# A change to a kernel

A Trainium2 kernel in raw Bass. Each change is traced through the code before it is run; then its result is given, and at the end why.

## The inputs

From the reference program:

~~~python
kernel_name = 'mk_xattn_seq_d4_seqx_r8_bd66a8'
~~~

The reference program's inputs, by name, type and shape:

~~~text
x: float32 [2, 256, 256]
ctx_2048: float32 [2, 512, 256]
mask_BxS2_ik0: int32 [2, 512]
mask_BxS2_bf1: bool [2, 512]
L0_xattn_q_w: float32 [256, 256]
L0_xattn_q_b: float32 [256]
L0_xattn_kv_w: float32 [256, 512]
L0_xattn_kv_b: float32 [512]
L0_xattn_out_w: float32 [256, 256]
L0_xattn_out_b: float32 [256]
L0_xattn_postnorm_w: float32 [256]
L0_xattn_mlp_w1: float32 [256, 1024]
L0_xattn_mlp_b1: float32 [1024]
L0_xattn_mlp_w2: float32 [1024, 256]
L0_xattn_mlp_b2: float32 [256]
L1_xattn_ln1_scale: float32 [256]
L1_xattn_ln1_offset: float32 [256]
L1_xattn_wq1: float32 [256, 2048]
L1_xattn_bq1: float32 [2048]
L1_xattn_wk1: float32 [256, 2048]
L1_xattn_bk1: float32 [2048]
L1_xattn_wv1: float32 [256, 2048]
L1_xattn_bv1: float32 [2048]
L1_xattn_wo1: float32 [2048, 256]
L1_xattn_bo1: float32 [256]
L1_xattn_bias_k1: float32 [1, 1, 16, 128]
L1_xattn_bias_v1: float32 [1, 1, 16, 128]
L1_xattn_ln2_scale: float32 [256]
L1_xattn_ln2_offset: float32 [256]
L1_xattn_wq2: float32 [256, 2048]
L1_xattn_bq2: float32 [2048]
L1_xattn_wk2: float32 [256, 2048]
L1_xattn_bk2: float32 [2048]
L1_xattn_wv2: float32 [256, 2048]
L1_xattn_bv2: float32 [2048]
L1_xattn_wo2: float32 [2048, 256]
L1_xattn_bo2: float32 [256]
L1_xattn_bias_k2: float32 [1, 1, 16, 128]
L1_xattn_bias_v2: float32 [1, 1, 16, 128]
L1_xattn_ln_mlp_scale: float32 [256]
L1_xattn_ln_mlp_offset: float32 [256]
L1_xattn_w_fc1: float32 [256, 1024]
L1_xattn_b_fc1: float32 [1024]
L1_xattn_w_fc2: float32 [1024, 256]
L1_xattn_b_fc2: float32 [256]
L2_xattn_Wq: float32 [256, 256]
L2_xattn_Wk: float32 [256, 256]
L2_xattn_Wv: float32 [256, 256]
L2_xattn_Wo: float32 [256, 256]
L2_xattn_ln_gamma: float32 [256]
L2_xattn_ln_beta: float32 [256]
L2_xattn_gate: float32 [1]
L3_xattn_ln1_w: float32 [256]
L3_xattn_ln1_b: float32 [256]
L3_xattn_q_w: float32 [256, 256]
L3_xattn_q_b: float32 [256]
L3_xattn_k_w: float32 [256, 256]
L3_xattn_k_b: float32 [256]
L3_xattn_v_w: float32 [256, 256]
L3_xattn_v_b: float32 [256]
L3_xattn_cproj_w: float32 [256, 256]
L3_xattn_cproj_b: float32 [256]
L3_xattn_ln2_w: float32 [256]
L3_xattn_ln2_b: float32 [256]
L3_xattn_fc_w: float32 [256, 1024]
L3_xattn_fc_b: float32 [1024]
L3_xattn_proj_w: float32 [1024, 256]
L3_xattn_proj_b: float32 [256]
~~~

## The kernel

This version passes the check below. Parts that the changes do not touch are left out, as marked.

~~~python
from contextlib import ExitStack
import numpy as np
import concourse.bass as bass
from concourse import mybir
F32 = mybir.dt.float32
F32R = mybir.dt.float32r
I32 = mybir.dt.int32
U8 = mybir.dt.uint8
ALU = mybir.AluOpType
ACT = mybir.ActivationFunctionType
AX = mybir.AxisListType
P = 128
B = 2
Q = 256
S = 512
D = 256
KT = D // P
ROWS = B * Q
RT = ROWS // P
CT = B * S // P
H = 16
DN = D // H
DW = 128
# ... lines 24 to 28 left out
def raw(ap):
    return ap.bitcast(F32)
class Ring:
    def __init__(self, banks, sem, name, regular):
        self.banks = banks
        self.n = len(banks)
        self.full = sem(f"{name}_full")
        self.hi_done = sem(f"{name}_hi_done")
        self.free = [sem(f"{name}_free{i}") for i in range(self.n)]
# ... lines 38 to 43 left out
    def wait_evacuated(self, engine, job, late=0):
        engine.wait_ge(self.free[job % self.n], job // self.n + 1 + late)
# ... lines 46 to 56 left out
        self.engine, self.done, self.count = engine, done, 0
# ... lines 58 to 61 left out
def row_statistics(nc, link, rows, tiles, stats, moments, shifted, eps, centred):
    for t in range(tiles):
        last = nc.vector.bn_stats(stats[:, t, :], rows[:, t, :])
# ... lines 65 to 67 left out
        last = nc.vector.bn_aggr(moments[:, t, :], stats[:, t, :])
# ... lines 69 to 75 left out
class Phase:
# ... lines 77 to 86 left out
    def sb(self, name, shape, dt=F32):
        return self.ctx.enter_context(self.nc.sbuf_tensor(f"{self.name}_{name}", shape, dt))
    def hilo(self, name, shape):
        return self.sb(name + "_hi", shape, F32R), self.sb(name + "_lo", shape, F32R)
    def psum(self, n):
        return [self.ctx.enter_context(self.nc.psum_tensor(f"{self.name}_bank{i}", [P, 512], F32)) for i in range(n)]
    def sem(self, name):
        self.sems.append(self.nc.alloc_semaphore(f"{self.name}_{name}"))
        return self.sems[-1]
    def ring(self, banks, regular=False):
        return Ring(banks, self.sem, "ring", regular)
    def block(self):
        return self.ctx.enter_context(self.nc.Block())
def transpose_context(nc, io, keep):
    with Phase(nc, "prep") as ph:
        ctx_rows = ph.sb("ctx_rows", [P, CT, D])
        ring = ph.ring(ph.psum(4))
        loaded, cleared, ident_ready = ph.sem("loaded"), ph.sem("cleared"), ph.sem("ident_ready")
        block = ph.block()
        jobs = [(keep["ctxT"], ctx_rows, kt, 4 * g) for kt in range(KT) for g in range(CT // 4)]
        jobs += [(keep["latT"], keep["x"], kt, 0) for kt in range(KT)]
        @block.sync
        def _(sp):
            sp.dma_start(ctx_rows[:, :, :], io["ctx_2048"].rearrange("b (t p) d -> p (b t) d", p=P)).then_inc(loaded, 16)
            sp.dma_start(keep["x"][:, :, :], io["x"].rearrange("b (t p) d -> p (b t) d", p=P)).then_inc(loaded, 16)
        @block.gpsimd
        def _(pool):
            nc.gpsimd.memset(keep["ident"][:, :], 0.0).then_inc(cleared, 1)
            pool.wait_ge(cleared, 1)
            nc.gpsimd.affine_select(out=keep["ident"][:, :], in_=keep["ident"][:, :], compare_op=ALU.not_equal, fill=1.0,
                                    base=0, pattern=[[-1, P]], channel_multiplier=1).then_inc(ident_ready, 1)
        @block.tensor
        def _(pe):
            pe.wait_ge(loaded, 32)
            pe.wait_ge(ident_ready, 1)
            for job, (_, rows, kt, t0) in enumerate(jobs):
                ring.wait_bank(pe, job)
                for t in range(4):
                    last = nc.tensor.transpose(ring.bank(job)[:, t * P:(t + 1) * P],
                                               rows[:, t0 + t, kt * P:(kt + 1) * P], keep["ident"][:, :])
                last.then_inc(ring.full, 1)
        @block.scalar
        def _(act):
            for job, (to, _, kt, t0) in enumerate(jobs):
                act.wait_ge(ring.full, job + 1)
                nc.scalar.copy(to[0][:, kt, t0 * P:t0 * P + 512], ring.bank(job)[:, :]).then_inc(ring.hi_done, 1)
        @block.vector
        def _(dve):
            for job, (to, _, kt, t0) in enumerate(jobs):
                dve.wait_ge(ring.hi_done, job + 1)
                nc.vector.tensor_tensor(to[1][:, kt, t0 * P:t0 * P + 512], ring.bank(job)[:, :],
                                        raw(to[0][:, kt, t0 * P:t0 * P + 512]), ALU.subtract).then_inc(ring.freed_by(job), 1)
def narrow_attention(nc, io, keep, cfg):
    name, nk, queries, sources = cfg["name"], cfg["nk"], cfg["queries"], cfg["keys"]
    nkt = nk // P
# ... lines 142 to 176 stand in the diff
        k0 = len(q_jobs)
        v0 = k0 + len(k_jobs)
        u0 = v0 + len(v_jobs)
        tj = 2 * nkt // 4
        HEADS = units * 4
        def key_source(part, kt, b, c0, n):
            src, per = (sources[0], S) if c0 < S else (sources[1], extra)
            at = b * per + (c0 if c0 < S else c0 - S)
            return src[part][:, kt, at:at + n]
        order = []
        for g in range(HEADS + 1):
            unit, j = divmod(g, 4)
            if g:
                order += [("T", g - 1, c) for c in range(tj)]
            if j == 2 and unit >= 1:
                order.insert(len(order) - tj, ("V", unit - 1, 0))
        order.append(("V", units - 1, 0))
        job_of = {what: u0 + i for i, what in enumerate(order)}
        o0 = u0 + len(order)
        by_act = lambda g, c: (c + (g if tj % 2 else 0)) % 2 == 0
        unit_copies = lambda unit: [job_of["T", 4 * unit + j, c] for j in range(4) for c in range(tj)]
        @block.sync
        def _(sp):
            for i in range(5):
                sp.dma_start(stage[:, i, :], io[cfg["w"]][:, i, :]).then_inc(loaded[i], 16)
                if i == 0:
                    sp.dma_start(bias[:, :], io[cfg["bias"]]).then_inc(small_loaded, 16)
# ... lines 204 to 242 stand in the diff
                                        ALU.mult, ALU.mult).then_inc(normed, 1)
        @block.tensor
        def _(pe):
            for job, (mt,) in enumerate(q_jobs):
                pe.wait_ge(w_lo, 1)
                ring.wait_bank(pe, job)
                for kt in range(KT):
                    last = product3(nc, ring.bank(job)[:, :], [t[:, kt, mt * P:(mt + 1) * P] for t in wq],
                                    [t[:, kt, :] for t in queries], kt == 0, kt == KT - 1)
                last.then_inc(ring.full, 1)
            for i, (mt, b, c0, n) in enumerate(k_jobs):
                job = k0 + i
                pe.wait_ge(w_lo, 2)
                ring.wait_bank(pe, job)
                for kt in range(KT):
                    last = product3(nc, ring.bank(job)[:, 0:n], [t[:, kt, mt * P:(mt + 1) * P] for t in wk],
                                    [key_source(part, kt, b, c0, n) for part in range(2)], kt == 0, kt == KT - 1)
                last.then_inc(ring.full, 1)
            for i, (b, t0) in enumerate(v_jobs):
                job = v0 + i
                pe.wait_ge(w_lo, 3)
                ring.wait_bank(pe, job)
                for t in range(2):
                    for kt in range(KT):
                        last = product3(nc, ring.bank(job)[:, t * D:(t + 1) * D],
                                        [key_source(part, kt, b, (t0 + t) * P, P) for part in range(2)],
                                        [t_[:, kt, :] for t_ in wv], kt == 0, kt == KT - 1)
                last.then_inc(ring.full, 1)
            def transpose_head(g):
                pe.wait_ge(normed, 2 * g + 2)
                for c in range(tj):
                    job = job_of["T", g, c]
                    ring.wait_bank(pe, job)
                    for i in range(4):
                        qt, kt = divmod(4 * c + i, nkt)
                        last = nc.tensor.transpose(ring.bank(job)[:, i * P:(i + 1) * P],
                                                   probs[:, (2 * g + qt) % 4, kt * P:(kt + 1) * P], keep["ident"][:, :])
                    last.then_inc(ring.full, 1)
            def product_v(unit):
                job = job_of["V", unit, 0]
                ring.wait_bank(pe, job)
                b, quad = divmod(unit, quads)
                for back in range(ring.n):
                    ring.wait_evacuated(pe, unit_copies(unit)[-1 - back])
# ... lines 287 to 293 stand in the diff
                last.then_inc(ring.full, 1)
# ... lines 295 to 310 stand in the diff
                if g:
                    transpose_head(g - 1)
            product_v(units - 1)
            ring.wait_evacuated(pe, job_of["V", units - 1, 0])
            pe.wait_ge(w_lo, 5)
            for t in range(RT):
                job = o0 + t
                ring.wait_bank(pe, job)
                for quad in range(quads):
                    last = product3(nc, ring.bank(job)[:, 0:D], [x[:, quad, t * P:(t + 1) * P] for x in attended],
                                    [x[:, quad, :] for x in wo], quad == 0, quad == quads - 1)
                last.then_inc(ring.full, 1)
        @block.scalar
        def _(act):
# ... lines 325 to 331 stand in the diff
            act.wait_ge(bias_ready, 1)
            for job in range(len(q_jobs)):
                act.wait_ge(ring.full, job + 1)
                nc.scalar.activation(qT[0][:, job, :], ring.bank(job)[:, :], ACT.Identity,
                                     bias=bias[:, job:job + 1]).then_inc(ring.hi_done, 1)
            for i, (mt, b, c0, n) in enumerate(k_jobs):
                job = k0 + i
# ... lines 339 to 345 stand in the diff
                for t in range(2):
                    last = nc.scalar.copy(v[:, b * nkt + t0 + t, :].rearrange("p (h d) -> p h d", h=H)[:, :, 0:DN],
                                          ring.bank(job)[:, t * D:(t + 1) * D].rearrange("p (h d) -> p h d", h=H))
                last.then_inc(ring.freed_by(job), 1)
            def evacuate(g):
                unit, j = divmod(g, 4)
                if j == 2 and unit >= 1:
                    high_v(unit - 1)
                for c in range(tj):
# ... lines 355 to 361 stand in the diff
                b, quad = divmod(unit, quads)
                act.wait_ge(ring.full, job + 1)
                nc.scalar.activation(attended[0][:, quad, b * Q:(b + 1) * Q], ring.bank(job)[:, 0:Q], ACT.Identity,
                                     bias=bias[:, 4 + quad:5 + quad]).then_inc(ring.hi_done, 1)
            for g in range(HEADS + 1):
                if g < HEADS:
                    for qt in range(2):
                        m = 2 * g + qt
                        act.wait_ge(max_done, m + 1)
                        if m >= 4:
                            act.wait_ge(ring.full, job_of["T", m // 2 - 2, tj - 1] + 1)
                        nc.scalar.activation(probs[:, m % 4, :], scores[m % 2][:, 0:nk], ACT.Exp,
                                             bias=neg_max[:, m % 4:m % 4 + 1],
                                             accum_out=row_sum[:, m % 4:m % 4 + 1]).then_inc(exp_done, 1)
                if g:
                    evacuate(g)
            high_v(units - 1)
        @block.vector
        def _(dve):
            link = Chain(dve, dve_done)
            dve.wait_ge(loaded[0], 16)
# ... lines 383 to 391 stand in the diff
            dve.wait_ge(bias_ready, 1)
            def low(job, nth, out, col, n):
                dve.wait_ge(ring.hi_done, nth + 1)
                nc.vector.scalar_tensor_tensor(out[1], ring.bank(job)[:, 0:n], bias[:, col:col + 1], raw(out[0]),
                                               ALU.add, ALU.subtract).then_inc(ring.freed_by(job), 1)
            for job in range(len(q_jobs)):
                low(job, job, [t[:, job, :] for t in qT], job, 512)
            for i, (mt, b, c0, n) in enumerate(k_jobs):
                low(k0 + i, k0 + i, [t[:, mt, b * nk + c0:b * nk + c0 + n] for t in kT], 2 + mt, n)
            def low_v(unit):
                b, quad = divmod(unit, quads)
                low(job_of["V", unit, 0], v0 + unit, [t[:, quad, b * Q:(b + 1) * Q] for t in attended], 4 + quad, Q)
            for g in range(HEADS + 1):
                if g < HEADS:
                    for m in (2 * g, 2 * g + 1):
                        dve.wait_ge(scores_full, m + 1)
                        nc.vector.tensor_reduce(neg_max[:, m % 4:m % 4 + 1], scores[m % 2][:, 0:nk], AX.X, ALU.max,
                                                negate=True).then_inc(max_done, 1)
                if g % 4 == 2 and g > 4:
                    low_v(g // 4 - 1)
                if g:
                    for c in range(tj):
# ... lines 414 to 420 stand in the diff
                        dve.wait_ge(exp_done, m + 1)
                        if m >= 4:
                            dve.wait_ge(normed, m - 3)
                        nc.vector.reciprocal(inverse[:, m % 4:m % 4 + 1],
                                             row_sum[:, m % 4:m % 4 + 1]).then_inc(inverse_done, 1)
            low_v(units - 1)
            if cfg["gated"]:
                dve.wait_ge(gate_ready, 1)
            for t in range(RT):
                last = nc.vector.tensor_tensor(keep["x"][:, t, :] if cfg["in_place"] else keep["sum"][:, t, :],
                                               keep["x"][:, t, :], out_bias[:, :], ALU.add)
            link(last)
            for t in range(RT):
                job = o0 + t
                rows = (keep["x"] if cfg["in_place"] else keep["sum"])[:, t, :]
                dve.wait_ge(ring.full, job + 1)
                nc.vector.scalar_tensor_tensor(rows, ring.bank(job)[:, 0:D], gate[:, 0:1] if cfg["gated"] else 1.0, rows,
                                               ALU.mult, ALU.add).then_inc(ring.freed_by(job), 1)
def normalised_rows(nc, io, keep, name, lnp, out, eps, context=False):
    with Phase(nc, name) as ph:
        parts = NormParts(ph, lnp, CT if context else RT)
        rows = ph.sb("ctx_rows", [P, CT, D]) if context else keep["x"]
        rows_loaded = ph.sem("rows_loaded")
        ring = ph.ring(ph.psum(4))
        block = ph.block()
        @block.sync
        def _(sp):
            parts.load(sp, io)
            if context:
                sp.dma_start(rows[:, :, :], io["ctx_2048"].rearrange("b (t p) d -> p (b t) d", p=P)).then_inc(rows_loaded, 16)
        @block.gpsimd
        def _(pool):
            parts.root(nc, pool)
        @block.tensor
        def _(pe):
            parts.transpose(nc, pe, ring, keep)
        @block.scalar
        def _(act):
            parts.scale(nc, act, ring)
        @block.vector
        def _(dve):
# ... lines 462 to 464 left out
            parts.normalise(nc, dve, link, rows, eps, True)
            parts.split(nc, dve, link, ring, out)
class NormParts:
    def __init__(self, ph, lnp, tiles=RT):
        self.lnp, self.tiles = lnp, tiles
        self.normed = ph.sb("normed", [P, tiles, D])
        self.whole = ph.sb("whole", [P, KT, tiles * P])
# ... lines 472 to 474 left out
        self.cols_loaded, self.power_set = ph.sem("cols_loaded"), ph.sem("power_set")
        self.shifted_ready, self.rstd_ready, self.normed_ready = ph.sem("shifted_ready"), ph.sem("rstd_ready"), ph.sem("normed_ready")
        self.dve_done = ph.sem("dve_done")
        self.jobs = [(kt, 4 * g) for kt in range(KT) for g in range(tiles // 4)]
# ... lines 479 to 485 left out
    def normalise(self, nc, dve, link, rows, eps, centred):
        row_statistics(nc, link, rows, self.tiles, self.stats, self.moments, self.shifted, eps,
                       centred).then_inc(self.shifted_ready, 1)
        dve.wait_ge(self.rstd_ready, 1)
        for t in range(self.tiles):
            mean = self.moments[:, t, 0:1] if centred else 0.0
            last = nc.vector.tensor_scalar(self.normed[:, t, :], rows[:, t, :], mean, self.rstd[:, t:t + 1],
                                           ALU.subtract, ALU.mult)
        last.then_inc(self.normed_ready, 1)
    def transpose(self, nc, pe, ring, keep):
        pe.wait_ge(self.normed_ready, 1)
        for job, (kt, t0) in enumerate(self.jobs):
# ... lines 498 to 500 left out
            last.then_inc(ring.full, 1)
    def scale(self, nc, act, ring):
        act.wait_ge(self.cols_loaded, 16)
        for job, (kt, t0) in enumerate(self.jobs):
            act.wait_ge(ring.full, job + 1)
# ... lines 506 to 508 left out
    def split(self, nc, dve, link, ring, out):
        for job, (kt, t0) in enumerate(self.jobs):
# ... lines 511 to 513 left out
            nc.vector.tensor_tensor(lo, whole, raw(hi), ALU.subtract).then_inc(ring.freed_by(job), 1)
def mlp(nc, io, keep, cfg):
    with Phase(nc, cfg["name"]) as ph:
        parts = NormParts(ph, cfg["lnp"])
        stage = ph.sb("stage", [P, 8, 512])
        w = ph.hilo("w", [P, 8, 512])
        b1 = ph.sb("b1", [P, FT])
        b2 = ph.sb("b2", [P, D])
        hT = ph.hilo("hT", [P, KT, ROWS])
        activated = ph.sb("activated", [P, 2, ROWS])
        hidden = ph.hilo("hidden", [P, FT, ROWS])
        ring = ph.ring(ph.psum(4))
        loaded = [ph.sem(f"loaded{i}") for i in range(4)]
        small_loaded, w_hi, w_lo = ph.sem("small_loaded"), ph.sem("w_hi"), ph.sem("w_lo")
        stored = keep["stored"]
        block = ph.block()
        w1 = [t[:, 0:4, :].rearrange("p (k s) n -> p k (s n)", k=KT) for t in w]
        w2 = [t[:, 4:8, :].rearrange("p s (g n) -> p (s g) n", g=2) for t in w]
        rows = keep[cfg["rows"]]
        up0 = KT
        down0 = up0 + FT
        @block.sync
        def _(sp):
            parts.load(sp, io)
            for i in range(4):
                sp.dma_start(stage[:, 2 * i:2 * i + 2, :], io[cfg["w"]][:, 2 * i:2 * i + 2, :]).then_inc(loaded[i], 16)
            sp.dma_start(b1[:, :], io[cfg["b1"]]).then_inc(small_loaded, 16)
            sp.dma_start(b2[:, :], io[cfg["b2"]].partition_broadcast(P)).then_inc(small_loaded, 16)
            if cfg["out"] is not None:
# ... lines 543 to 550 left out
        def _(pe):
            parts.transpose(nc, pe, ring, keep)
            for m in range(FT):
# ... lines 554 to 557 left out
                pe.wait_ge(w_lo, 4)
                ring.wait_bank(pe, job)
                for kt in range(KT):
                    last = product3(nc, ring.bank(job)[:, :], [t[:, kt, m * P:(m + 1) * P] for t in w1],
                                    [t[:, kt, :] for t in hT], kt == 0, kt == KT - 1)
                last.then_inc(ring.full, 1)
            pe.wait_ge(w_lo, 8)
            for t in range(RT):
                job = down0 + t
                ring.wait_bank(pe, job)
                for f in range(FT):
                    if t == 0:
                        ring.wait_evacuated(pe, up0 + f)
                    last = product3(nc, ring.bank(job)[:, 0:D], [x[:, f, t * P:(t + 1) * P] for x in hidden],
                                    [x[:, f, :] for x in w2], f == 0, f == FT - 1)
                last.then_inc(ring.full, 1)
        @block.scalar
        def _(act):
            for i in range(8):
                act.wait_ge(loaded[i // 2], 16)
                nc.scalar.copy(w[0][:, i, :], stage[:, i, :]).then_inc(w_hi, 1)
            parts.scale(nc, act, ring)
            act.wait_ge(small_loaded, 32)
            for m in range(FT):
                job = up0 + m
                act.wait_ge(ring.full, job + 1)
                if m >= 2:
                    ring.wait_evacuated(act, job - 2)
                nc.scalar.activation(activated[:, m % 2, :], ring.bank(job)[:, :], cfg["gelu"],
                                     bias=b1[:, m:m + 1]).then_inc(ring.hi_done, 1)
        @block.vector
        def _(dve):
            link = Chain(dve, parts.dve_done)
            parts.normalise(nc, dve, link, rows, cfg["eps"], cfg["centred"])
            for i in range(8):
                dve.wait_ge(w_hi, i + 1)
                nc.vector.tensor_tensor(w[1][:, i, :], stage[:, i, :], raw(w[0][:, i, :]), ALU.subtract).then_inc(w_lo, 1)
# ... lines 595 to 600 left out
            for m in range(FT):
# ... lines 602 to 604 left out
                nc.vector.tensor_tensor(hidden[1][:, m, :], activated[:, m % 2, :], raw(hidden[0][:, m, :]),
                                        ALU.subtract).then_inc(ring.freed_by(job), 1)
            for t in range(RT):
                job = down0 + t
                dve.wait_ge(ring.full, job + 1)
                nc.vector.tensor_tensor(keep["x"][:, t, :], ring.bank(job)[:, 0:D], keep["x"][:, t, :],
                                        ALU.add).then_inc(ring.freed_by(job), 1)
def wide_prologue(nc, io, keep, cfg):
    name, i = cfg["name"], cfg["index"]
    with Phase(nc, name + "_pre") as ph:
        parts = NormParts(ph, f"L1_ln{i}p")
        wq = ph.sb("wq", [P, KT, H * DW])
        bias_k = ph.sb("bias_k", [P, H * DW])
        product = ph.sb("product", [P, KT, H * DW])
        folded = ph.sb("folded", [P, KT, H])
# ... lines 620 to 622 left out
        wo = ph.sb("wo", [P, H, D])
        ring = ph.ring(ph.psum(4))
        loaded, small_loaded, wo_loaded = ph.sem("loaded"), ph.sem("small_loaded"), ph.sem("wo_loaded")
        set_up, folded_ready, spread_ready = ph.sem("set_up"), ph.sem("folded_ready"), ph.sem("spread_ready")
        block = ph.block()
        @block.sync
        def _(sp):
# ... lines 630 to 632 left out
            sp.dma_start(wq[:, :, :], io[f"L1_wq{i}"].rearrange("(k p) n -> p k n", p=P)).then_inc(loaded, 16)
            sp.dma_start(wo[:, :, :], io[f"L1_wo{i}"].rearrange("(h p) n -> p h n", p=P)).then_inc(wo_loaded, 16)
# ... lines 635 to 640 left out
        def _(pe):
            pe.wait_ge(spread_ready, 1)
            pe.wait_ge(wo_loaded, 16)
            for h in range(H):
                last = nc.tensor.matmul(ring.bank(2)[0:H, 0:D], spread[:, h, :], wo[:, h, :], start=h == 0, stop=h == H - 1)
# ... lines 646 to 649 left out
            for t in range(RT):
                out = ring.bank(3)[:, t * H:(t + 1) * H]
                for kt in range(KT):
                    nc.tensor.matmul(out, parts.whole[:, kt, t * P:(t + 1) * P], folded[:, kt, :], start=kt == 0, stop=False)
                last = nc.tensor.matmul(out, ones[:, :], cols[:, 4, :], start=False, stop=True)
            last.then_inc(ring.full, 1)
        @block.scalar
        def _(act):
            parts.scale(nc, act, ring)
            act.wait_ge(ring.full, 3)
            nc.scalar.copy(keep["bias_values"][:, :], ring.bank(2)[0:H, 0:D]).then_inc(ring.freed_by(2), 1)
# ... lines 661 to 663 left out
        def _(dve):
# ... lines 665 to 668 left out
            nc.vector.tensor_tensor(spread[:, :, :].rearrange("p a b -> p (a b)")[:, 0:H * H:H + 1], cols[:, 3, :], cols[:, 2, :],
                                    ALU.subtract).then_inc(spread_ready, 1)
# ... lines 671 to 673 left out
            for kt in range(KT):
                link(nc.vector.tensor_tensor(product[:, kt, :], wq[:, kt, :], bias_k[:, :], ALU.mult))
            for kt in range(KT):
# ... lines 677 to 680 left out
def wide_attention(nc, io, keep, cfg):
    name, i = cfg["name"], cfg["index"]
    UN = 2 * B
    SK = S // P
# ... lines 685 to 688 left out
    with Phase(nc, name) as ph:
        stage = [ph.sb(f"stage{j}", [P, 2048]) for j in range(2)]
        w = [ph.hilo(f"w{j}", [P, 1536]) for j in range(2)]
        wo = [ph.hilo(f"wo{j}", [P, 2, D]) for j in range(2)]
        q = [ph.hilo(f"q{j}", [P, 2, ROWS]) for j in range(2)]
        k = [ph.hilo(f"k{j}", [P, 2, B * S]) for j in range(2)]
        v = [ph.hilo(f"v{j}", [P, CT, 2 * DW]) for j in range(2)]
        cols = ph.sb("cols", [P, 4, H])
        bk = ph.sb("bk", [P, H])
        out_bias = ph.sb("out_bias", [P, D])
        probs = ph.sb("probs", [P, 2, 2, S])
        probsT = [ph.hilo(f"probsT{j}", [P, 2 * SK * P]) for j in range(2)]
        attended = [ph.hilo(f"attended{j}", [P, Q]) for j in range(2)]
# ... lines 702 to 704 left out
        bias_probsT = ph.sb("bias_probsT", [H, ROWS])
        banks = ph.psum(4)
        scores = ph.ctx.enter_context(nc.psum_tensor(f"{name}_scores", [P, 2, S], F32))
        sums = ph.ctx.enter_context(nc.psum_tensor(f"{name}_sums", [P, RT, D], F32))
        ring = ph.ring(banks)
        loaded, small_loaded = [ph.sem(f"loaded{j}") for j in range(2)], ph.sem("small_loaded")
        pool_done, w_ready, wo_ready = ph.sem("pool_done"), ph.sem("w_ready"), ph.sem("wo_ready")
        cols_scaled, out_done, scores_full = ph.sem("cols_scaled"), ph.sem("out_done"), ph.sem("scores_full")
        max_done, exp_done, normed, dve_done = ph.sem("max_done"), ph.sem("exp_done"), ph.sem("normed"), ph.sem("dve_done")
        sums_full = ph.sem("sums_full")
# ... lines 715 to 720 left out
        for g in range(LAST + 2):
            p, u = divmod(g, UN)
            if g:
                for qt in range(2):
                    job_of["T", g - 1, qt] = n
# ... lines 726 to 734 left out
        def unit(g):
            p, u = divmod(g, UN)
            return p % 2, u // B, u % B, 2 * p + u // B
        @block.sync
        def _(sp):
            for p in range(PAIRS):
                if p >= 2:
                    sp.wait_ge(wo_ready, p - 1)
                sp.dma_start(stage[p % 2][:, :], io[f"L1_w{i}"][p]).then_inc(loaded[p % 2], 16)
# ... lines 744 to 748 left out
        def _(pool):
            link = Chain(pool, pool_done)
            for p in range(PAIRS):
                j = p % 2
                pool.wait_ge(loaded[j], 16 * (p // 2 + 1))
                link(nc.gpsimd.tensor_scalar(stage[j][:, 0:512], stage[j][:, 0:512], scale, 1.0, ALU.mult, ALU.mult))
                if p >= 2:
                    pool.wait_ge(ring.full, job_of[p - 2, PROJ[-1]] + 1)
                link(nc.gpsimd.tensor_scalar(w[j][0][:, :], stage[j][:, 0:1536], 1.0, 1.0, ALU.mult, ALU.mult))
                nc.gpsimd.tensor_tensor(w[j][1][:, :], stage[j][:, 0:1536], raw(w[j][0][:, :]), ALU.subtract).then_inc(w_ready, 1)
                if p >= 2:
                    pool.wait_ge(out_done, UN * (p - 1))
                part = stage[j][:, 1536:2048]
                link(nc.gpsimd.tensor_scalar(wo[j][0][:, :, :].rearrange("p h n -> p (h n)"), part, 1.0, 1.0, ALU.mult, ALU.mult))
                nc.gpsimd.tensor_tensor(wo[j][1][:, :, :].rearrange("p h n -> p (h n)"), part,
                                        raw(wo[j][0][:, :, :]).rearrange("p h n -> p (h n)"), ALU.subtract).then_inc(wo_ready, 1)
        @block.tensor
        def _(pe):
            def project(p, item):
                j, job = p % 2, job_of[p, item]
                wq, wk, wv = ([t[:, c * 512:(c + 1) * 512].rearrange("p (k n) -> p k n", k=KT) for t in w[j]] for c in range(3))
                ring.wait_bank(pe, job)
                for t in range(2 if item[0] == "v" else 1):
                    for kt in range(KT):
                        if item[0] == "q":
                            out = ring.bank(job)[:, :]
                            lhs, rhs = both(wq, np.s_[:, kt, item[1] * DW:(item[1] + 1) * DW]), both(keep["hT"], np.s_[:, kt, :])
                        elif item[0] == "k":
                            out = ring.bank(job)[:, :]
                            lhs = both(wk, np.s_[:, kt, item[1] * DW:(item[1] + 1) * DW])
                            rhs = both(keep["ctxT"], np.s_[:, kt, item[2] * S:(item[2] + 1) * S])
                        else:
                            out = ring.bank(job)[:, t * 2 * DW:(t + 1) * 2 * DW]
                            lhs = both(keep["ctxT"], np.s_[:, kt, (item[1] + t) * P:(item[1] + t + 1) * P])
                            rhs = both(wv, np.s_[:, kt, :])
                        last = product3(nc, out, lhs, rhs, kt == 0, kt == KT - 1)
                last.then_inc(ring.full, 1)
            def score(g):
                j, hh, b, h = unit(g)
                if g:
                    pe.wait_ge(exp_done, 3 * g - 1)
                for qt in range(2):
                    at = b * Q + qt * P
                    last = product3(nc, scores[:, qt, :], both(q[j], np.s_[:, hh, at:at + P]),
                                    both(k[j], np.s_[:, hh, b * S:(b + 1) * S]), True, True)
                last.then_inc(scores_full, 1)
            def transposes(g):
                for qt in range(2):
                    job = job_of["T", g, qt]
                    pe.wait_ge(normed, 2 * g + qt + 1)
                    ring.wait_bank(pe, job)
                    for kt in range(SK):
                        last = nc.tensor.transpose(ring.bank(job)[:, kt * P:(kt + 1) * P],
                                                   probs[:, g % 2, qt, kt * P:(kt + 1) * P], keep["ident"][:, :])
                    last.then_inc(ring.full, 1)
            def product_v(g):
                j, hh, b, h = unit(g)
# ... lines 806 to 809 left out
                for kt in range(SK):
                    weights = [t[:, :].rearrange("p (q k n) -> p q k n", q=2, k=SK)[:, :, kt, :] for t in probsT[g % 2]]
                    last = product3(nc, ring.bank(job)[:, 0:Q], both(v[j], np.s_[:, b * SK + kt, hh * DW:(hh + 1) * DW]),
                                    weights, kt == 0, kt == SK - 1)
                last.then_inc(ring.full, 1)
            def output(g):
                j, hh, b, h = unit(g)
                pe.wait_ge(wo_ready, g // UN + 1)
                ring.wait_evacuated(pe, job_of["V", g])
                for qt in range(2):
                    last = product3(nc, sums[:, b * 2 + qt, :], both(attended[g % 2], np.s_[:, qt * P:(qt + 1) * P]),
                                    both(wo[j], np.s_[:, hh, :]), h == 0 and qt == 0, False, loose=True)
# ... lines 822 to 825 left out
            for g in range(LAST + 2):
                p, u = divmod(g, UN)
# ... lines 828 to 850 left out
            last.then_inc(ring.full, 1)
# ... lines 852 to 856 left out
        def destination(p, item):
# ... lines 858 to 860 left out
            if item[0] == "k":
                return both(k[j], np.s_[:, item[1], item[2] * S:(item[2] + 1) * S])
# ... lines 863 to 868 left out
        def _(act):
            def high(job, out, column, n=512):
                act.wait_ge(ring.full, job + 1)
                source = ring.bank(job)[:, 0:n]
                if column is None:
                    nc.scalar.copy(out, source).then_inc(ring.hi_done, 1)
# ... lines 875 to 880 left out
            for g in range(LAST + 2):
                p, u = divmod(g, UN)
                if g:
                    for qt in range(2):
                        high(job_of["T", g - 1, qt], probsT[(g - 1) % 2][0][:, qt * 512:(qt + 1) * 512], None)
                if g <= LAST:
                    act.wait_ge(max_done, g + 1)
                    for qt in range(2):
                        nc.scalar.activation(probs[:, g % 2, qt, :], scores[:, qt, :], ACT.Exp, bias=neg_max[:, g % 2, qt:qt + 1],
                                             accum_out=row_sum[:, g % 2, qt:qt + 1]).then_inc(exp_done, 1)
# ... lines 891 to 894 left out
                if g:
                    j, hh, b, h = unit(g - 1)
                    high(job_of["V", g - 1], attended[(g - 1) % 2][0][:, :], cols[:, 2, h:h + 1], Q)
            job = job_of["bias"]
            act.wait_ge(ring.full, job + 1)
            nc.scalar.copy(bias_probsT[:, :], ring.bank(job)[0:H, :]).then_inc(ring.freed_by(job), 1)
        @block.vector
        def _(dve):
            link = Chain(dve, dve_done)
            highs = [0]
            def low(job, out, column, n=512):
# ... lines 906 to 908 left out
                if column is None:
                    nc.vector.tensor_tensor(out[1], source, raw(out[0]), ALU.subtract).then_inc(ring.freed_by(job), 1)
                else:
                    nc.vector.scalar_tensor_tensor(out[1], source, column, raw(out[0]), ALU.add,
                                                   ALU.subtract).then_inc(ring.freed_by(job), 1)
# ... lines 914 to 921 left out
            for g in range(LAST + 2):
                p, u = divmod(g, UN)
                s = g % 2
                if g <= LAST:
                    j, hh, b, h = unit(g)
                    dve.wait_ge(scores_full, g + 1)
                    link(nc.vector.tensor_reduce(top[:, :], scores[:, :, :], AX.X, ALU.max))
# ... lines 929 to 932 left out
                if g:
                    for qt in range(2):
                        low(job_of["T", g - 1, qt], [t[:, qt * 512:(qt + 1) * 512] for t in probsT[(g - 1) % 2]], None)
                if g <= LAST:
# ... lines 937 to 940 left out
                    for qt in range(2):
                        nc.vector.tensor_scalar(probs[:, s, qt, :], probs[:, s, qt, :], inverse[:, qt:qt + 1], None,
# ... lines 943 to 946 left out
                if g:
                    j, hh, b, h = unit(g - 1)
                    low(job_of["V", g - 1], both(attended[(g - 1) % 2], np.s_[:, :]), cols[:, 2, h:h + 1], Q)
# ... lines 950 to 952 left out
def program(nc, io):
    with ExitStack() as ctx:
        def sb(name, shape, dt=F32):
            return ctx.enter_context(nc.sbuf_tensor(name, shape, dt))
        keep = {"x": sb("x_rows", [P, RT, D]), "sum": sb("sum_rows", [P, RT, D]), "ident": sb("ident", [P, P]),
                "bias_scores": sb("bias_scores", [P, RT, H]), "neg_bias_scores": sb("neg_bias_scores", [P, RT, H]),
                "bias_values": sb("bias_values", [H, D])}
        for name, n in (("ctxT", B * S), ("latT", ROWS)):
            keep[name] = sb(name + "_hi", [P, KT, n], F32R), sb(name + "_lo", [P, KT, n], F32R)
# ... lines 962 to 964 left out
        narrow_attention(nc, io, keep, dict(
            name="L0a", nk=S + Q, queries=keep["latT"], keys=[keep["ctxT"], keep["latT"]], mask="mask_ik0", mask_dtype=I32,
            w="L0_w", bias="L0_bias", out_bias="L0_bo", gate="L2_gate", gated=False, scale=1.0 / DN, in_place=False))
        mlp(nc, io, keep, dict(name="L0m", rows="sum", lnp="L0_lnp", eps=1e-6, centred=False, w="L0_wm", b1="L0_b1", b2="L0_b2",
                               gelu=ACT.Gelu_apprx_tanh, out=None))
        for i in (1, 2):
            cfg = dict(name=f"L1a{i}", index=i)
            wide_prologue(nc, io, keep, cfg)
            wide_attention(nc, io, keep, cfg)
        mlp(nc, io, keep, dict(name="L1m", rows="x", lnp="L1_lnmp", eps=1e-5, centred=True, w="L1_wm", b1="L1_b1", b2="L1_b2",
# ... lines 975 to 988 left out
def plain_rows(nc, keep):
    with Phase(nc, "L2q") as ph:
        ring = ph.ring(ph.psum(4))
        block = ph.block()
        @block.tensor
        def _(pe):
            for kt in range(KT):
# ... lines 996 to 998 left out
                last.then_inc(ring.full, 1)
        @block.scalar
        def _(act):
            for kt in range(KT):
                act.wait_ge(ring.full, kt + 1)
                nc.scalar.copy(keep["hT"][0][:, kt, :], ring.bank(kt)[:, :]).then_inc(ring.hi_done, 1)
# ... lines 1005 to 1009 left out
def kernel(**inputs):
# ... lines 1011 to 1051 left out
    for n in (1, 2):
        wq, wk, wv, wo = (a[f"L1_xattn_w{m}{n}"] for m in "qkvo")
# ... lines 1054 to 1068 left out
~~~

## The check

Each version is built for the chip and then run in the instruction-level simulator with its race detector on. The run must end, and the outputs must be finite and agree with the reference within bounds. A version can fail by a data race, a semaphore race, a deadlock, NaN or inf, wrong values, a read of memory that it has not written, or a refusal by the build. The simulator fills memory that was never written with NaN and refuses most reads of bytes that still belong to an earlier tile. The race detector takes semaphore waits and drains, with what follows from them, as order. Queue order serves between TensorE's matmuls and transposes, except in the row-tile case below; on another engine it does not order a compute instruction's write after an earlier compute instruction's read, whatever the distance. It also counts as data races, when nothing orders them, two engines on one PSUM bank and 32-partition quadrant, reads included; two matmuls from different row tiles of one tiling mode into one bank and quadrant; and two Pool instructions in which different Q7 cores both read or both write the same 16 partitions, the cores being counted from each operand's start partition. A wait on an engine's compute instruction covers its earlier compute instructions. Most reads of SBUF or PSUM bytes last written under another tensor's name are refused, padding included.

## Change 1, to the kernel above

~~~diff
--- before.py
+++ after.py
@@ -142,35 +142,45 @@
     extra = nk - S
     quads = H // 4
     units = B * quads
+    OCTETS = B * KT
     with Phase(nc, name) as ph:
-        w = ph.hilo("w", [P, 5, 512])
+        w_qkv = ph.sb("w_qkv", [P, 2, 3, 512], F32R)
+        w_out = ph.sb("w_out", [P, 2, 2, 512], F32R)
         bias = ph.sb("bias", [P, 8])
         out_bias = ph.sb("out_bias", [P, D])
         gate = ph.sb("gate", [P, 1])
-        mask_raw = ph.sb("mask_raw", [1, B * S], cfg["mask_dtype"])
         mask_row = ph.sb("mask_row", [1, B, nk], F32R)
         qT = ph.hilo("qT", [P, KT, ROWS])
         kT = ph.hilo("kT", [P, KT, B * nk])
         v = ph.sb("v", [P, B * nkt, H * 32])
-        k_stack = [ph.sb(f"k_stack{i}", [P, 2, nk], F32R) for i in range(2)]
-        q_stack = [ph.sb(f"q_stack{i}", [P, 4, Q], F32R) for i in range(2)]
+        k_stack = [ph.sb("k_stack", [P, 4, nk], F32R),
+                   w_qkv[:, :, :, :].rearrange("p s i n -> p (s i n)")[:, 0:4 * nk].rearrange("p (t n) -> p t n", t=4)]
+        q_stack = [ph.sb(f"q_stack{i}", [P, 8, Q], F32R) for i in range(2)]
         probs = ph.sb("probs", [P, 4, nk])
-        probsT = ph.sb("probsT", [P, 6, 2 * nkt * P])
-        stage = probsT[:, :, :].rearrange("p s n -> p (s n)")[:, 0:5 * 512].rearrange("p (i n) -> p i n", i=5)
+        TSLOTS = 5
+        probsT = ph.sb("probsT", [P, TSLOTS, 2 * nkt * P])
+        flat = probsT[:, :, :].rearrange("p s n -> p (s n)")
+        stage = flat[:, 0:5 * 512].rearrange("p (i n) -> p i n", i=5)
+        mask_raw = flat[0:1, 5 * 512:5 * 512 + B * S].bitcast(cfg["mask_dtype"])[:, 0:B * S]
         neg_max, row_sum, inverse = ph.sb("neg_max", [P, 4]), ph.sb("row_sum", [P, 4]), ph.sb("inverse", [P, 4])
         attended = ph.hilo("attended", [P, quads, ROWS])
         banks = ph.psum(4)
         scores = [ph.ctx.enter_context(nc.psum_tensor(f"{name}_scores{i}", [P, 1024], F32)) for i in range(2)]
         ring = ph.ring(banks)
+        q_dram = nc.dram_tensor(f"{name}_q_dram", [2, D, ROWS], F32).ap()
+        k_dram = nc.dram_tensor(f"{name}_k_dram", [2, D, B * nk], F32).ap()
+        mask_dram = nc.dram_tensor(f"{name}_mask_dram", [1, B, nk], F32).ap()
+        written = [ph.sem(f"written{i}") for i in range(KT)]
         loaded, small_loaded = [ph.sem(f"loaded{i}") for i in range(5)], ph.sem("small_loaded")
         q_scaled, w_hi, w_lo = ph.sem("q_scaled"), ph.sem("w_hi"), ph.sem("w_lo")
-        zeroed, cleared, mask_ready, gate_ready, resid_ready = ph.sem("zeroed"), ph.sem("cleared"), ph.sem("mask_ready"), ph.sem("gate_ready"), ph.sem("resid_ready")
+        zeroed, padded, cleared, mask_ready, gate_ready, resid_ready = ph.sem("zeroed"), ph.sem("padded"), [ph.sem(f"cleared{i}") for i in range(2)], ph.sem("mask_ready"), ph.sem("gate_ready"), ph.sem("resid_ready")
         stack_loaded = [ph.sem(f"stack_loaded{i}") for i in range(2)]
         scores_full, max_done, exp_done = ph.sem("scores_full"), ph.sem("max_done"), ph.sem("exp_done")
         inverse_done, normed, dve_done, bias_ready = ph.sem("inverse_done"), ph.sem("normed"), ph.sem("dve_done"), ph.sem("bias_ready")
         block = ph.block()
-        wq, wk, wv = ([t[:, i, :].rearrange("p (k n) -> p k n", k=KT) for t in w] for i in range(3))
-        wo = [t[:, 3:5, :].rearrange("p s (g n) -> p (s g) n", g=2) for t in w]
+        w = [[w_qkv[:, part, i, :] if i < 3 else w_out[:, part, i - 3, :] for i in range(5)] for part in range(2)]
+        wq, wk, wv = ([w[part][i].rearrange("p (k n) -> p k n", k=KT) for part in range(2)] for i in range(3))
+        wo = [w_out[:, part, :, :].rearrange("p s (g n) -> p (s g) n", g=2) for part in range(2)]
         q_jobs = [(mt,) for mt in range(KT)]
         k_jobs = [(mt, b, c0, n) for mt in range(KT) for b in range(B) for c0, n in ([(0, S)] + ([(S, extra)] if extra else []))]
         v_jobs = [(b, 2 * i) for b in range(B) for i in range(nkt // 2)]
@@ -204,39 +214,48 @@
                     sp.dma_start(mask_raw[:, :], io[cfg["mask"]]).then_inc(small_loaded, 16)
                     sp.dma_start(gate[:, :], io[cfg["gate"]].partition_broadcast(P)).then_inc(small_loaded, 16)
                     sp.dma_start(out_bias[:, :], io[cfg["out_bias"]].partition_broadcast(P)).then_inc(small_loaded, 16)
-            sp.wait_ge(cleared, 4)
-            sp.wait_ge(mask_ready, 1)
-            ring.wait_evacuated(sp, v0 - 1)
-            if v0 >= 2:
-                ring.wait_evacuated(sp, v0 - 2)
-            for u in range(units):
-                b, quad = divmod(u, quads)
-                r = u % 2
-                if u >= 2:
-                    sp.wait_ge(scores_full, 8 * (u - 1))
-                for j in range(4):
-                    h = 4 * quad + j
-                    a, pt, src, kt = h % 2, j // 2, 16 * (h % 8), h // 8
+            for kt in range(KT):
+                ring.wait_evacuated(sp, kt)
+                k_last = k0 + (kt + 1) * len(k_jobs) // KT - 1
+                ring.wait_evacuated(sp, k_last)
+                for part in range(2):
+                    rows = slice(kt * P, (kt + 1) * P)
+                    sp.dma_start(q_dram[part, rows, :], raw(qT[part][:, kt, :])).then_inc(written[kt], 16)
+                    sp.dma_start(k_dram[part, rows, :], raw(kT[part][:, kt, :])).then_inc(written[kt], 16)
+                if kt == 0:
+                    sp.wait_ge(mask_ready, 1)
+                    sp.dma_start(mask_dram, raw(mask_row[:, :, :])).then_inc(written[kt], 16)
+            for o in range(OCTETS):
+                b, kt, r = o // KT, o % KT, o % 2
+                if b == 0:
+                    sp.wait_ge(written[kt], 64 if kt else 80)
+                sp.wait_ge(cleared[r], 3)
+                if o >= 2:
+                    sp.wait_ge(scores_full, 16 * (o - 1))
+                for a in range(2):
                     for c, (kp, qp) in enumerate(((0, 0), (0, 1), (1, 0))):
                         row = 64 * a + 16 * c
-                        sp.dma_start(raw(k_stack[r][row:row + 16, pt, :]),
-                                     raw(kT[kp][src:src + 16, kt, b * nk:(b + 1) * nk])).then_inc(stack_loaded[r], 16)
-                        sp.dma_start(raw(q_stack[r][row:row + 16, j, :]),
-                                     raw(qT[qp][src:src + 16, kt, b * Q:(b + 1) * Q])).then_inc(stack_loaded[r], 16)
+                        for to, of, at, n in ((k_stack[r][row:row + 16, :, :], k_dram[kp], b * nk, nk),
+                                              (q_stack[r][row:row + 16, a:8:2, :], q_dram[qp], b * Q, Q)):
+                            heads = of[kt * P:(kt + 1) * P, at:at + n].rearrange("(t a r) n -> a r t n", a=2, r=DN)[a]
+                            sp.dma_start(raw(to), heads).then_inc(stack_loaded[r], 16)
                     row = 64 * a + 48
-                    sp.dma_start(raw(k_stack[r][row:row + 1, pt, :]), raw(mask_row[0:1, b, :])).then_inc(stack_loaded[r], 16)
-        stack_dmas = 28
+                    sp.dma_start(raw(k_stack[r][row:row + 1, :, :]),
+                                 mask_dram[0:1, b:b + 1, :].broadcast_to([1, 4, nk])).then_inc(stack_loaded[r], 16)
+        stack_dmas = 14
         @block.gpsimd
         def _(pool):
+            nc.gpsimd.memset(raw(mask_row[:, :, :]), 0.0)
+            nc.gpsimd.memset(v[:, :, :], 0.0).then_inc(padded, 1)
             for r in range(2):
-                nc.gpsimd.memset(raw(k_stack[r][:, :, :]), 0.0)
                 nc.gpsimd.memset(raw(q_stack[r][:, :, :]), 0.0).then_inc(zeroed, 1)
-            nc.gpsimd.memset(raw(mask_row[:, :, :]), 0.0)
-            nc.gpsimd.memset(v[:, :, :], 0.0).then_inc(zeroed, 1)
-            pool.wait_ge(zeroed, 3)
-            for r in range(2):
+                pool.wait_ge(zeroed, r + 1)
                 for a in range(2):
-                    nc.gpsimd.memset(raw(q_stack[r][64 * a + 32:64 * a + 64, a:4:2, :]), 1.0).then_inc(cleared, 1)
+                    nc.gpsimd.memset(raw(q_stack[r][64 * a + 32:64 * a + 64, a:8:2, :]), 1.0).then_inc(cleared[r], 1)
+                pool.wait_ge(cleared[r], 2)
+                if r:
+                    pool.wait_ge(ring.full, u0)
+                nc.gpsimd.memset(raw(k_stack[r][:, :, :]), 0.0).then_inc(cleared[r], 1)
             for m in range(2 * HEADS):
                 pool.wait_ge(inverse_done, m + 1)
                 nc.gpsimd.tensor_scalar(probs[:, m % 4, :], probs[:, m % 4, :], inverse[:, m % 4:m % 4 + 1], 1.0,
@@ -287,7 +306,7 @@
                 for kt in range(nkt):
                     for j in range(4):
                         g = 4 * unit + j
-                        moving = probsT[:, g % 6, :].rearrange("p (t k n) -> p t k n", t=2, k=nkt)[:, :, kt, :]
+                        moving = probsT[:, g % TSLOTS, :].rearrange("p (t k n) -> p t k n", t=2, k=nkt)[:, :, kt, :]
                         last = nc.tensor.matmul(ring.bank(job)[32 * j:32 * j + 32, 0:Q],
                                                 v[:, b * nkt + kt, 32 * (4 * quad + j):32 * (4 * quad + j) + 32],
                                                 moving, start=kt == 0, stop=kt == nkt - 1)
@@ -295,16 +314,17 @@
             for g in range(HEADS + 1):
                 unit, j = divmod(g, 4)
                 if g < HEADS:
-                    r = unit % 2
-                    if j == 0:
-                        pe.wait_ge(stack_loaded[r], 16 * stack_dmas * (unit // 2 + 1))
+                    octet, e = divmod(g, 8)
+                    r = octet % 2
+                    if e == 0:
+                        pe.wait_ge(stack_loaded[r], 16 * stack_dmas * (octet // 2 + 1))
                     for qt in range(2):
                         m = 2 * g + qt
                         if m >= 2:
                             pe.wait_ge(exp_done, m - 1)
                         for c0, n in [(0, S)] + ([(S, extra)] if extra else []):
-                            last = nc.tensor.matmul(scores[m % 2][:, c0:c0 + n], q_stack[r][:, j, qt * P:(qt + 1) * P],
-                                                    k_stack[r][:, j // 2, c0:c0 + n], start=True, stop=True)
+                            last = nc.tensor.matmul(scores[m % 2][:, c0:c0 + n], q_stack[r][:, e, qt * P:(qt + 1) * P],
+                                                    k_stack[r][:, e // 2, c0:c0 + n], start=True, stop=True)
                         last.then_inc(scores_full, 1)
                 if j == 2 and unit >= 1:
                     product_v(unit - 1)
@@ -325,7 +345,7 @@
             act.wait_ge(q_scaled, 1)
             for i in range(5):
                 act.wait_ge(loaded[i], 16)
-                nc.scalar.copy(w[0][:, i, :], stage[:, i, :]).then_inc(w_hi, 1)
+                nc.scalar.copy(w[0][i], stage[:, i, :]).then_inc(w_hi, 1)
             act.wait_ge(small_loaded, 64)
             if cfg["gated"]:
                 nc.scalar.activation(gate[:, :], gate[:, :], ACT.Tanh).then_inc(gate_ready, 1)
@@ -339,7 +359,7 @@
                 act.wait_ge(ring.full, job + 1)
                 nc.scalar.activation(kT[0][:, mt, b * nk + c0:b * nk + c0 + n], ring.bank(job)[:, 0:n], ACT.Identity,
                                      bias=bias[:, 2 + mt:3 + mt]).then_inc(ring.hi_done, 1)
-            act.wait_ge(cleared, 4)
+            act.wait_ge(padded, 1)
             for i, (b, t0) in enumerate(v_jobs):
                 job = v0 + i
                 act.wait_ge(ring.full, job + 1)
@@ -355,7 +375,7 @@
                     if by_act(g - 1, c):
                         job = job_of["T", g - 1, c]
                         act.wait_ge(ring.full, job + 1)
-                        nc.scalar.copy(probsT[:, (g - 1) % 6, c * 512:(c + 1) * 512],
+                        nc.scalar.copy(probsT[:, (g - 1) % TSLOTS, c * 512:(c + 1) * 512],
                                        ring.bank(job)[:, :]).then_inc(ring.freed_by(job), 1)
             def high_v(unit):
                 job = job_of["V", unit, 0]
@@ -383,9 +403,9 @@
             nc.vector.tensor_scalar(stage[:, 0, :], stage[:, 0, :], cfg["scale"], None, ALU.mult).then_inc(q_scaled, 1)
             for i in range(5):
                 dve.wait_ge(w_hi, i + 1)
-                nc.vector.tensor_tensor(w[1][:, i, :], stage[:, i, :], raw(w[0][:, i, :]), ALU.subtract).then_inc(w_lo, 1)
+                nc.vector.tensor_tensor(w[1][i], stage[:, i, :], raw(w[0][i]), ALU.subtract).then_inc(w_lo, 1)
             dve.wait_ge(small_loaded, 64)
-            dve.wait_ge(cleared, 4)
+            dve.wait_ge(padded, 1)
             nc.vector.tensor_scalar(bias[:, 0:2], bias[:, 0:2], cfg["scale"], None, ALU.mult).then_inc(bias_ready, 1)
             nc.vector.tensor_scalar(mask_row[0:1, :, 0:S], mask_raw[0:1, :].rearrange("o (b s) -> o b s", b=B), 0.0, MASKED,
                                     ALU.is_equal, ALU.mult).then_inc(mask_ready, 1)
@@ -414,7 +434,7 @@
                         if not by_act(g - 1, c):
                             job = job_of["T", g - 1, c]
                             dve.wait_ge(ring.full, job + 1)
-                            nc.vector.tensor_copy(probsT[:, (g - 1) % 6, c * 512:(c + 1) * 512],
+                            nc.vector.tensor_copy(probsT[:, (g - 1) % TSLOTS, c * 512:(c + 1) * 512],
                                                   ring.bank(job)[:, :]).then_inc(ring.freed_by(job), 1)
                 if g < HEADS:
                     for m in (2 * g, 2 * g + 1):
~~~

### Trace

1. The diff in order.
 - Allocation: `w` becomes `w_qkv` [P,2,3,512] and `w_out`. `k_stack[0]` is [P,4,nk], and `k_stack[1]` is a view of `w_qkv`. `q_stack` has 8 slots, `probsT` has 5. `mask_raw` becomes a view of `probsT`. Three DRAM scratch tensors are new, with `written`, `padded` and a list `cleared`.
 - Sync: qT, kT and the mask are stored to DRAM, then stacks are loaded per octet with 14 DMAs.
 - Pool: the memsets are reordered, and `k_stack[1]` is cleared after `ring.full` reaches u0.
 - PE: octet indexing and TSLOTS. ACT and DVE: weight views, `padded`, TSLOTS.

2. Shapes. nk = 512+256 = 768, nkt = 6, extra = 256, quads 4, units 8, HEADS 32, OCTETS 4, tj = 3. `w_qkv` holds 2·3·512 = 3072 elements per partition, and 4·nk = 3072, so the view fits exactly. `probsT` is 5·1536 = 7680 elements; stage uses 2560 and `mask_raw` 2560..3584, which also fits. The bitcast from F32 to I32 keeps the count at 1024.

3. Space. Changes per partition in bytes: w stays 20480 in total (12288+8192). `mask_raw` gives back 4096. `k_stack` goes from 2·6144 to one of 12288, net 0. `q_stack` goes from 2·4096 to 2·8192, adding 8192. `probsT` falls from 36864 to 30720, giving back 6144. Net is −2048, so space cannot newly overflow in the call with nk = 768.

4. Octet mapping. Octet o has b = o//2, kt = o%2. Head g = 8o+e; unit = g//4 = 2o + e//4, whose b = unit//4 = o//2, quad = unit%4, and h = 4·quad+j. For o=1, e=5: unit 3, quad 3, j=1, h=13 = 8·1+5. Source rows of head h in `qT` are 16·(h%8) of tile h//8. In the DRAM view "(t a r) n" with a=2, r=16, row = 32t+16a+r, so local head 2t+a matches e = 2t+a. `k_stack` slot t = e//2, `q_stack` slot `a:8:2` gives 4 slots e = a+2t. Heads of the other parity are zero in `q_stack` slot e, since rows 64(1−a).. are never loaded there, and the ones rows 64a+32..64a+63 are set only for slots `a:8:2`; row 64a+32..47 is then overwritten by the c=2 load. Row 64a+48 picks up the mask; rows 49..63 of `k_stack` are zero. The products match the earlier layout.

5. DMA shapes. Destination [16,4,768] against "(t a r) n -> a r t n"[a] = [16,4,768], and for q [16,4,256]. Both agree. The partition dimension is dim 0. The mask source `mask_dram[0:1, b:b+1, :].broadcast_to([1,4,nk])` is [1,1,768] widened to [1,4,768]; only the source repeats. The store `mask_dram` [1,B,nk] from `mask_row` agrees. Both sides are F32 through `raw`, so no cast is needed on sync.

6. Counts. Per octet: 2·(3·2+1) = 14 DMAs, equal to `stack_dmas`. `written[0]`: 4 stores + mask = 5·16 = 80; `written[1]`: 64. The waits are 80 and 64, each the full total. For b=1, the same queue has already waited in o=0,1, so the order holds. `stack_loaded[r]` waits 224·(octet//2+1); octet 2's loads start only after `scores_full` ≥ 16, which needs PE to have passed octet 0's wait at 224. No mixing of increments occurs.

7. Is the store of kT ordered after all its jobs? k_jobs per mt: 2·2 = 4, total 8. `k_last` for kt=0 is 2+4−1 = 5, for kt=1 it is 9. `wait_evacuated(job)` is on DVE's free semaphore of bank job%4, value job//4+1. For k_last 5, bank 1 at 2. DVE's `low` runs jobs in order, and a wait on an instruction covers DVE's earlier ones, so jobs 0..5 are covered; each `low` follows its ACT `hi_done`. For kt=0 `wait_evacuated(0)` precedes. Could bank 1's semaphore be met by a different increment? Job 9 on bank 1 comes later, so value 2 is job 5. Waits use ≥, increments by DVE for these jobs. V jobs are incremented by ACT: job 10 on bank 2, after bank 2's job 6 by DVE; PE's `wait_bank` orders that chain.

8. Does the sync queue lose a cover? The old waits on `mask_ready` and v0−2 are gone for both; now `mask_ready` is waited at kt=0. `mask_row` is memset by Pool before `padded`; DVE waits `padded` before writing it. Pool's `padded` rides on the v memset, later on the same engine, and covers the mask memset. Latent columns S..nk stay zero, written.

9. `k_stack[1]` aliases `w_qkv`. Last readers: wq, wk, wv matmuls in jobs below u0, and DVE/ACT splits. Pool waits `ring.full` ≥ u0: all q, k, v jobs done on PE, each after `w_lo` up to 3. Reads by DVE of `w_qkv` precede w_lo 3, and ACT's writes precede that. `w_out` (i = 3, 4) is separate. So the memset is ordered. Is `ring.full` reachable? u0 = 2+8+6 = 16. V jobs need ACT, which waits only `padded`, not `cleared`, so no cycle. Can T jobs overshoot? The wait is ≥, harmless.
 Then "a read of bytes last written under another tensor's name": the view is written under `w_qkv` by memset and DMA, and read as `w_qkv`. `k_stack[1]` is F32R, same dtype as the parent. The three-level merge "p s i n -> p (s i n)" is contiguous.

10. `cleared[r]`: two q memsets, then wait 2, then the k memset gives 3. Sync waits 3 before loading. Two ones-memsets start at partitions 32 and 96 with 32 rows each, writing disjoint partitions after `zeroed` r+1. For r=0 the wait is 1, r=1 waits 2. Does Pool's late stop harm? For r=1 Pool blocks until ring.full 16, then clears and reaches normalisation with `inverse_done`. PE needs `normed` for T(0), after the v jobs, so Pool is past. Sync at o=0 needs only `cleared[0]`. No cycle.
 Two Pool instructions on the same partitions writing: the core is counted from the start partition, so a memset starting at 32 with 32 rows uses cores 0,1 on partitions 32..63, while the zero memset's cores 2,3 write them; `zeroed` orders these. The ones at 96 and 32 are disjoint. The k memset starts at partition 0 and touches another tensor. The first `mask_row` memset is on one partition. These close.

11. `mask_raw` and `stage` live in `probsT`. `probsT` slot 0 is 0..1535, slot 1 to 3071, slot 2 to 4607. ACT/DVE copies into slot 0 at g−1=0 come after PE's T jobs, which follow `w_lo` 3 at least. Stage elements i=3,4 are 1536..2559, in slot 1. DVE's w_lo 4, 5 reads precede `mask_ready`, `bias_ready` and everything from `low` on DVE; ACT waits `bias_ready` before its q jobs. So ACT's later copies follow the mask read if `bias_ready` covers it; `bias_ready` precedes the mask instruction in DVE order. But DVE's `low(0)` follows, and T jobs need `scores_full`, hence DMAs waiting `mask_ready`. ACT writes slot 2 after a chain through sync. That is closed. The dma writes of `mask_raw` finish at `small_loaded` 64. Partition 0 only is loaded, and only it is read.

12. TSLOTS 5: T copy g into slot g%5 overwrites head g−5. The reader V(unit) reads heads 4u..4u+3. Order: V(u−1) is issued in PE at j=2 of unit u, g=4u+2, before `transpose_head(g−1 = 4u+1)`. At that point heads up to 4u have been transposed. Head 4u takes slot (4u)%5; it displaces head 4u−5, of unit u−2, whose V ran at g=4u−2. Head 4u+1 displaces 4u−4, the first of unit u−1, read by V(u−1), issued just before T(4u+1). In order on PE: the T job's `full` wait by ACT/DVE covers V(u−1). T(4u+1) follows V in PE, and completion is in order by the Trainium skill's tensor-engine page. Safe with exactly 5.
 The `order` list: at j==2, V is inserted before the T entries of g−1, consistent.

13. PE octet wait and `scores_full`: o≥2 waits 16(o−1): 8 heads × 2 = 16 per octet. Octet 2 refills slot 0 after 16, octet 0's scores. Correct. DRAM scratch reads of `q_dram` follow `written` semaphores; distinct row ranges per kt.

14. `normed` DMA hazards: `raw(qT)` reads are never followed by a write in this phase. Is `v` padded before ACT writes? `padded` covers it. A later kernel phase reuses the memory after a block exit, as before; stack DMAs are all awaited by PE, and store DMAs by sync through `written`. `keep` is untouched.

15. Weighing. The riskiest access is the clear and load of `k_stack[1]` over `w_qkv`, closed by `pool.wait_ge(ring.full, u0)` with `cleared[r]` at 3. The next is the five-slot `probsT`, closed by V before T(4u+1). Remaining doubt lies in builder treatment of DRAM scratch and `broadcast_to`. The forecast is a pass.

Verdict before the run: it passes the check (chance of passing: 77 in 100).

### Result

The version passed the check.

## Why change 1 passed

A near version failed with a data race:

~~~text
RaceCondition: Serialization hazard (Pool instruction with Q7 core 0 writing SBUF partitions 32-47 then Pool instruction with Q7 core 2 writing SBUF partitions 32-47): the earlier instruction is Pool instruction #11 and engine Pool is only synchronized with Pool instructions through #10 when the current instruction issues; two Q7 cores both reading, or both writing, the same 16 SBUF partitions at the same time can corrupt data and hang the Pool engine (seen on trn2 hardware). Make the Pool engine wait for the earlier instruction's completion before it issues the current one.
Earlier instruction:
[cut]
~~~

From that version to this one:

~~~diff
--- before.py
+++ after.py
@@ -253,4 +253,5 @@
                 for a in range(2):
                     nc.gpsimd.memset(raw(q_stack[r][64 * a + 32:64 * a + 64, a:8:2, :]), 1.0).then_inc(cleared[r], 1)
+                pool.wait_ge(cleared[r], 2)
                 if r:
                     pool.wait_ge(ring.full, u0)
~~~

The version holds, and its weakest place is Pool's new order. In each trip the ones memset on `q_stack[r][64 * a + 32:64 * a + 64, a:8:2, :]` is now followed by the memset of `k_stack[r][:, :, :]`. With a = 0 the first starts at partition 32, so core 0 writes 32-47. The second starts at partition 0, so core 2 writes 32-47. The tensors differ, but the deciding rule, in the check and in the message, is about two Q7 cores writing the same 16 SBUF partitions, and it takes no account of the tensor.

`pool.wait_ge(cleared[r], 2)` makes Pool wait for both ones memsets first. The near version lacks only that line, and its message names just this: core 0, then core 2, both writing partitions 32-47. `zeroed` covers only the memsets before the ones. The pair is likely the a = 0 ones memset and the `k_stack[0]` memset; the message does not name them, and the r = 1 pair was not run to a report.

In the earlier kernel the `k_stack` memsets came before `pool.wait_ge(zeroed, 3)` and the ones memsets after it. The Pool work that followed them waited for `inverse_done`, which could rise only after sync's `wait_ge(cleared, 4)`.

On a chip. No chip run of this version is shown, and a pass in the simulator leaves that open.

The trace in hindsight. The forecast was right, and one reason in step 10 does not hold. Step 10 decided the risky place only in part: it counted "two q memsets, then wait 2, then the k memset gives 3", and placed cores 0,1 on partitions 32..63. It then closed the later memset with "starts at partition 0 and touches another tensor", which cannot close it, since the rule counts partitions. The wait on `cleared[r]` at 2 closes it. Step 15 ranked the `w_qkv` overlay as riskiest and did not name this pair. Its doubt over DRAM scratch and `broadcast_to` is settled for the build and simulator only.

To carry over. When a change reorders Pool memsets, compare each with all the earlier ones, not only the one just before it, by start partition and partition range, even across different tensors. Where different cores write the same 16 partitions, find a Pool wait on the earlier memset or on a later Pool compute instruction, directly or through another engine's wait for it, or an explicit drain, between the two.
